# A change to a kernel

A Trainium2 kernel in raw Bass. Each change is traced through the code before it is run; then its result is given, and at the end why.

## The inputs

From the reference program:

~~~python
kernel_name = 'mk_flamingo_gated_d1_seqx_r8_9b323c'
~~~

The reference program's inputs, by name, type and shape:

~~~text
x: float32 [32, 64, 128]
ctx_1024: float32 [32, 64, 128]
mask_BxS2_bk0: bool [32, 64]
g_xattn: float32 [1]
g_ffn: float32 [1]
L0_xattn_g1: float32 [128]
L0_xattn_b1: float32 [128]
L0_xattn_g2: float32 [128]
L0_xattn_b2: float32 [128]
L0_xattn_Wq: float32 [128, 1024]
L0_xattn_Wkv: float32 [128, 2048]
L0_xattn_Wout: float32 [1024, 128]
L0_ffn_gate_w: float32 [8, 128]
L0_ffn_wi_gate: float32 [8, 512, 128]
L0_ffn_wi_up: float32 [8, 512, 128]
L0_ffn_wo: float32 [8, 128, 512]
~~~

## The kernel

This version passes the check below. Parts that the changes do not touch are left out, as marked.

~~~python
# ... lines 1 to 4 stand in the diff
F32R = mybir.dt.float32r
BF16 = mybir.dt.bfloat16
U32 = mybir.dt.uint32
I32 = mybir.dt.int32
U8 = mybir.dt.uint8
ALU = mybir.AluOpType
ACT = mybir.ActivationFunctionType
AX_X = mybir.AxisListType.X
P = 128
B, S, D = 32, 64, 128
HEADS, DH = 16, 64
EPS = 1e-5
E, F = 8, 512
TOP_K = 2
N = B * S
CAP = max(int(N / E * 1.25), 1)
ROWS = TOP_K * CAP
# ... lines 22 to 24 left out
GB = 4
NG = B // GB
HALVES = 2 * GB
PAIRS = 4
GT = GB * S
TC = GT // P
ROW = D + 1
EMPTY = float(1 << 22)
FC = F // P
# ... lines 34 to 45 stand in the diff
            return ctx.enter_context(nc.semaphore(name))
        x_flat = x.rearrange("b s d -> (b s) d")
# ... lines 48 to 52 left out
        before = sb("before", [P, P], BF16)
# ... lines 54 to 60 left out
        minus_half = sb("minus_half", [P, GB])
# ... lines 62 to 68 left out
        A = sb("A", [P, 2, HEADS, D], F32R)
        Bw = sb("Bw", [P, 2, HEADS, D], F32R)
        tok = sb("tok", [P, 2, GB, D])
        X = sb("X", [P, 2, 2, GB, D], F32R)
        XT = sb("XT", [P, 2, 2, GB, P], F32R)
        stats = sb("stats", [P, GB, 6])
        moments = sb("moments", [P, GB, 2])
        var_adj = sb("var_adj", [P, GB])
        rstd = sb("rstd", [P, GB])
        mask_u8 = sb("mask_u8", [1, 2, GT], U8)
        mask_g = sb("mask_g", [1, 2, GB, S], BF16)
# ... lines 80 to 107 left out
        ratio1 = sb("ratio1", [P, TC])
        wts = sb("wts", [P, TC, TOP_K])
        wts_g = sb("wts_g", [P, TC, TOP_K])
# ... lines 111 to 116 stand in the diff
            gate_sb = sb("gate_sb", [E, D], F32, first)
            w_t = sb("w_t", [P, 3 * HEADS // 2, P], F32, first)
        with ExitStack() as second:
            px = sb("px", [P, 2, 2, GB, HEADS, S], F32R, second)
            q = sb("q", [P, 2, 2, GB, HEADS, S], F32R, second)
        with ExitStack() as third:
            hid = sb("hid", [P, TOP_K, 2, FC, CAP], F32R, third)
            hid_full = sb("hid_full", [P, 4, CAP], F32, third)
            yet = sb("yet", [P, ROWS], F32, third)
            ye = sb("ye", [P, 2, SC, D], F32, third)
# ... lines 127 to 132 stand in the diff
        with ExitStack() as fourth:
            y_pick = sb("y_pick", [P, TOP_K, NT, D], F32, fourth)
            part = sb("part", [P, NT, D], F32, fourth)
# ... lines 136 to 138 left out
        tr_bank = bank("tr")
        px_bank = bank("pxb")
        q_bank = [bank("q0"), bank("q1")]
# ... lines 142 to 150 stand in the diff
        empty_ready, slots_empty = sem("empty_ready"), sem("slots_empty")
        const_step, consts = sem("const_step"), sem("consts")
        gate_copied, tanh_done = sem("gate_copied"), sem("tanh_done")
        wt_done, wt_copied = sem("wt_done"), sem("wt_copied")
        ab_done, ab_hi, ab_lo = sem("ab_done"), sem("ab_hi"), sem("ab_lo")
# ... lines 156 to 159 left out
        xt_done, xt_hi, xt_lo = sem("xt_done"), sem("xt_hi"), sem("xt_lo")
        q_done, q_hi, q_lo = sem("q_done"), sem("q_hi"), sem("q_lo")
# ... lines 162 to 165 left out
        px_done, px_hi, px_lo = sem("px_done"), sem("px_hi"), sem("px_lo")
# ... lines 167 to 172 left out
        slot_done = sem("slot_done")
# ... lines 174 to 177 left out
        turned, turned_hi, turned_lo, rows_done = sem("turned"), sem("turned_hi"), sem("turned_lo"), sem("rows_done")
# ... lines 179 to 203 left out
        TURN_AFTER = {0: 0, 1: 1, 2: 2, 5: 3, 6: 4}
        TURN_BANK = (tr_bank, r_bank, tr_bank, r_bank, tr_bank)
# ... lines 206 to 211 stand in the diff
        def turned_into(part, p, j):
            if j < 3:
                return flat(ewt[:, p, j, part])
            return xe_t[:, p, part, 0:512] if j == 3 else xe_t[:, p, part, 512:ROWS]
        def turn_bank(e, j):
            if isinstance(e, int) and e == 0:
                return (sc_bank[0], sc_bank[1], q_bank[0], r_bank, tr_bank)[j]
            return TURN_BANK[j]
        LAST = NG * HALVES
        block = ctx.enter_context(nc.Block())
        @block.sync
        def _(sp):
            def load_tok(n, p):
                sp.dma_start(tok[0:S, p], ctx_in[n * GB:(n + 1) * GB].rearrange("b s d -> s b d")).then_inc(in_tok[p], 16)
                sp.dma_start(tok[S:P, p], x[n * GB:(n + 1) * GB].rearrange("b s d -> s b d")).then_inc(in_tok[p], 16)
                sp.dma_start(mask_u8[:, p], mask[n * GB:(n + 1) * GB].rearrange("b s -> (b s)").unsqueeze(0)
                             ).then_inc(in_tok[p], 16)
            def load_resid(n, p):
                sp.dma_start(x1[:, p], x_flat[n * GT:(n + 1) * GT, :].rearrange("(c p) d -> p c d", p=P)
# ... lines 231 to 233 left out
            sp.dma_start(wkv_sb[:, 0:HEADS * DH], Wkv[:, 0:HEADS * DH]).then_inc(in_k, 16)
            for j, g in enumerate((g1, b1)):
                sp.dma_start(affine[0:S, j], g.partition_broadcast(S)).then_inc(in_affine, 16)
            for j, g in enumerate((g2, b2)):
                sp.dma_start(affine[S:P, j], g.partition_broadcast(S)).then_inc(in_affine, 16)
            sp.dma_start(wkv_sb[:, HEADS * DH:], Wkv[:, HEADS * DH:]).then_inc(in_v, 16)
# ... lines 240 to 253 left out
            def store_x1(n, p):
                sp.wait_ge(x1_done, n + 1)
                sp.dma_start(x1_tokens[n * GT:(n + 1) * GT, :].rearrange("(c p) d -> p c d", p=P), x1[:, p]
# ... lines 257 to 276 left out
            def load_inputs(e, p):
                sp.dma_start(xe[:, p], x_slots[bass.ds(e * ROWS, ROWS), :].rearrange("(c p) d -> p c d", p=P)
                             ).then_inc(in_xe[p], 16)
            sp.wait_ge(s_done, LAST)
# ... lines 281 to 311 left out
        def _(pool):
# ... lines 313 to 329 left out
            const(pool.memset(var_scale[S:P], 1.0 + EPS))
            const(pool.memset(var_eps[S:P], EPS * EPS))
# ... lines 332 to 350 left out
            def ln_rstd(n):
                pool.wait_ge(stats_step, n * 2 * GB + 2 * GB)
# ... lines 353 to 357 left out
            def ln_gain(n, p):
                pool.wait_ge(normed_done, n + 1)
                pool.tensor_tensor(tok[:, p], tok[:, p], affine[:, 0:1, :].broadcast_to((P, GB, D)),
                                   ALU.mult).then_inc(scaled_done, 1)
            def ln_shift(n, p):
                pool.wait_ge(scaled_done, n + 1)
                pool.tensor_tensor(tok[:, p], tok[:, p], affine[:, 1:2, :].broadcast_to((P, GB, D)),
# ... lines 365 to 381 left out
            def token_rstd(n):
                pool.wait_ge(t_stats_step, n * 2 * TC + 2 * TC)
                apart(pool)
                pool.tensor_scalar(t_var[:], t_moments[:, :, 1], EPS, None, ALU.add).then_inc(t_rstd_step, 1)
                pool.wait_ge(t_rstd_step, n * 2 + 1)
                pool.tensor_tensor(t_rstd[:], t_var[:], minus_half[:, 0:TC], ALU.pow).then_inc(t_rstd_step, 1)
            def number_tokens(n, p):
                pool.wait_ge(xn_free, n + 1)
                apart(pool)
                pool.tensor_copy(xn[:, p, :, D], token_f[:, bass.ds(n * TC, TC)]).then_inc(xn_done, 1)
            def count_tokens(n):
                pool.wait_ge(pos_done, n + 1)
                for c in range(TC):
                    pool.tensor_tensor(counts[:], counts[:], onehot[:, TOP_K * c:TOP_K * (c + 1), :].rearrange(
                        "p k e -> p (k e)"), ALU.add).then_inc(counts_step, 1)
                    pool.wait_ge(counts_step, n * TC + c + 2)
                pool.wait_ge(wts_done, n + 1)
                apart(pool)
                pool.tensor_copy(wts_all[:, bass.ds(n * TC, TC), :], wts_g[:]).then_inc(wts_kept, 1)
            def scatter(n, p, k):
                if k == 0:
                    pool.wait_ge(slot_done, n + 1)
                    apart(pool)
                for c in range(TC):
                    i = TOP_K * c + k
                    pool.indirect_dma_start(x_slots, bass.IndirectOffsetOnAxis(slot[:, p, i:i + 1], 0),
                                            xn[:, p, c], None, bounds_check=SLOTS - 1, oob_is_err=False
                                            ).then_inc(scattered[p], 16)
            def group(g, p, y, tail, ln, more):
                for i in range(HALVES):
                    normalise(g * HALVES + i, i)
                    if tail and i == 0:
                        token_rstd(g - 2)
                        number_tokens(g - 2, p)
                    if ln and i == 1:
                        ln_rstd(g + 2)
                    if more and i == 2:
# ... lines 419 to 422 left out
                        ln_shift(g + 2, p)
                    if tail and i == 5:
# ... lines 425 to 441 stand in the diff
                                   ALU.subtract).then_inc(hid_lo[0], 1)
            def send_rows(e, p, c):
                pool.indirect_dma_start(y_tokens, bass.IndirectOffsetOnAxis(row_i[:, p, c:c + 1], 0),
                                        ye[:, p, c], None, bounds_check=TOP_K * N - 1, oob_is_err=False
# ... lines 446 to 450 left out
            def expert(e, p, number):
                first = isinstance(e, int) and e == 0
                if not first:
                    if not (isinstance(e, int) and e == 1):
# ... lines 455 to 458 left out
                if not first:
# ... lines 460 to 474 left out
        def _(act):
            def copy_wt(k):
                act.wait_ge(wt_done, k + 1)
                act.copy(flat(w_t[:, 4 * k:4 * k + 4]), setup_banks[k][:]).then_inc(wt_copied, 1)
# ... lines 479 to 481 left out
            def X_round(n, p):
                if not (isinstance(n, int) and n < 2):
                    act.wait_ge(px_done, (n - 1) * HALVES)
                act.wait_ge(tok_done, n + 1)
                act.copy(X[:, p, 0], tok[:, p]).then_inc(X_hi, 1)
            def ab_round(k):
# ... lines 488 to 499 stand in the diff
            act.dma_start(gains[:, 0:1], g_xattn.partition_broadcast(P)).then_inc(in_small, 16)
            act.dma_start(gains[:, 1:2], g_ffn.partition_broadcast(P)).then_inc(in_small, 16)
            for k in range(4):
                ab_round(k)
            copy_wt(4)
# ... lines 505 to 515 stand in the diff
            def softmax(u, i, early):
                r = i % 2
                act.wait_ge(max_done, u + 1)
                if not early:
# ... lines 520 to 524 left out
            def probs_round(v, i, early):
                act.wait_ge(tr_done, v + 1)
                if not early:
                    act.wait_ge(px_done, v - 1)
                act.copy(probs_t[:, i % 2, 0], tr_bank[:]).then_inc(tr_hi, 1)
            def px_round(v, p, i):
                b, hf = divmod(i, 2)
                act.wait_ge(px_done, v + 1)
                act.copy(flat(px[:, p, 0, b, 8 * hf:8 * hf + 8]), px_bank[:]).then_inc(px_hi, 1)
            def copy_y(n):
                act.wait_ge(y_done, n + 1)
                act.copy(flat(yt[:]), y_bank[:, 0:GT]).then_inc(y_copied, 1)
            def copy_xnt(n):
                act.wait_ge(xnt_done, n + 1)
                act.copy(flat(xn_t[:]), r_bank[:, 0:GT]).then_inc(xnt_copied, 1)
# ... lines 540 to 542 left out
            def group(g, p, y, tail, ln, more):
                start = isinstance(g, int) and g == 0
                for i in range(HALVES):
                    u = g * HALVES + i
                    softmax(u, i, start and i < 2)
                    if ln and i == 7:
# ... lines 549 to 554 stand in the diff
                        px_round(u - 2, p if i >= 2 else 1 - p, (i - 2) % HALVES)
                    if not (start and i < 1):
                        probs_round(u - 1, (i - 1) % 2, start and i < 3)
                    if tail and i == 2:
# ... lines 559 to 579 stand in the diff
            turn_round(0, 0, 4)
            def hid_round(e, u):
                k, f = divmod(u, FC)
                act.wait_ge(hid_done, e * UNITS + u + 1)
                act.copy(hid[:, k, 0, f], hid_full[:, u % 4]).then_inc(hid_hi, 1)
            def copy_yet(e, k):
                act.wait_ge(yet_done, e * TOP_K + k + 1)
                act.copy(yet[:, k * CAP:(k + 1) * CAP], Y_BANK[k][:, 0:CAP]).then_inc(yet_copied, 1)
            def expert(e, p, number):
                first = isinstance(e, int) and e == 0
                for u in range(UNITS):
                    act.wait_ge(gu_done, e * UNITS + u + 1)
                    act.activation(silu[:, u % 2], sc_bank[u % 2][:, 0:CAP], ACT.Silu).then_inc(silu_done, 1)
                    if not (first and u == 0):
# ... lines 594 to 597 left out
                    if u == 2 and not first:
# ... lines 599 to 601 left out
                    if number is not None and u in TURN_AFTER:
                        turn_round(e + 1, 1 - p, TURN_AFTER[u])
# ... lines 604 to 607 left out
            for r in range(4):
                act.wait_ge(picked[r], 16 * TOP_K)
                for c in range(4 * r, 4 * r + 4):
                    act.activation(scaled[:, c], y_pick[:, 1, c], ACT.Copy, scale=wts_all[:, c, 1:2]
                                   ).then_inc(scaled2_done, 1)
        @block.tensor
        def _(pe):
            def product(o, w, v, n, start=True, stop=True, **kw):
                for t, (a, b) in enumerate(((0, 0), (0, 1), (1, 0))):
                    mm = pe.matmul(o, w(a), v(b), start=start and t == 0, stop=stop and t == 2, **kw)
                return mm
            def transpose_w(k):
                for j in range(4):
                    c = 4 * k + j
                    src = wq_sb[:, c * P:(c + 1) * P] if c < 8 else wkv_sb[:, (c - 8) * P:(c - 7) * P]
                    mm = pe.transpose(setup_banks[k][:, j * P:(j + 1) * P], src, ident[:])
                mm.then_inc(wt_done, 1)
            def transpose_tok(n, p, dst):
                pe.wait_ge(tok_done, n + 1)
                for b in range(GB):
                    mm = pe.transpose(dst[:, b * P:(b + 1) * P], tok[:, p, b], ident[:])
                mm.then_inc(xt_done, 1)
            def combine_weights(k):
                for j in range(4):
                    h = 8 * (k % 4 // 2) + 2 * j + k % 2
                    rows = slice(DH * (h % 2), DH * (h % 2) + DH)
                    if k < 4:
# ... lines 635 to 647 stand in the diff
            pe.wait_ge(in_q, 16)
            transpose_w(0)
            transpose_w(1)
# ... lines 651 to 654 left out
            for k in range(4):
                combine_weights(k)
# ... lines 657 to 660 left out
            pe.transpose(y_bank[:, 0:E], gate_sb[:], ident[0:E, 0:E]).then_inc(gate_done, 1)
            transpose_tok(0, 0, r_bank)
            pe.wait_ge(in_wout, 16)
# ... lines 664 to 679 stand in the diff
                    pe.wait_ge(mask_ready, g + 1)
                if i < 2:
                    pe.wait_ge(q_lo, g * 8 + 4 * i + 4)
                if not early:
                    pe.wait_ge(exp_done, (u - 1) * PAIRS)
                s = sc_bank[i % 2][:].rearrange("p (j k) -> p j k", j=PAIRS)
                pe.matmul(s[:, :, 0:S], ones[0:1, :], mask_g[:, p, b:b + 1].broadcast_to((1, PAIRS, S)),
                          start=True, stop=False, skip_group_check=True)
                for j in range(PAIRS):
                    h = 2 * (PAIRS * hf + j)
                    mm = product(s[:, j], lambda a: flat(q[:, p, a, b, h:h + 2]), lambda c: XT[:, p, c, b], P,
                                 start=False, stop=j == PAIRS - 1, skip_group_check=True)
                mm.then_inc(s_done, 1)
            def transpose_probs(v, i, early):
                pe.wait_ge(norm_done, v + 1)
                if not early:
                    pe.wait_ge(tr_lo, v)
                for j in range(PAIRS):
                    mm = pe.transpose(tr_bank[:, j * P:(j + 1) * P], probs[:, i % 2, j], ident[:])
                mm.then_inc(tr_done, 1)
            def mix(v, p, i, early):
                pe.wait_ge(tr_lo, v + 1)
                if i == 0:
                    pe.wait_ge(X_lo, 1 if early else mix_group[0] + 1)
                if not early:
                    pe.wait_ge(px_lo, v)
                product(px_bank[:], lambda a: X[:, p, a, i // 2], lambda b: probs_t[:, i % 2, b], 512
# ... lines 707 to 714 stand in the diff
                                 start=h == 0, stop=h == HEADS - 1)
                if h1 == HEADS:
                    mm.then_inc(y_done, 1)
            def transpose_y(n):
                pe.wait_ge(y_copied, n + 2)
                for c in range(TC):
                    mm = pe.transpose(r_bank[:, c * P:(c + 1) * P], yt[:, c], ident[:])
                mm.then_inc(yt_done, 1)
            def transpose_xn(n, p):
                pe.wait_ge(xn_done, n * (TC + 1) + TC + 1)
                for c in range(TC):
                    mm = pe.transpose(r_bank[:, c * P:(c + 1) * P], xn[:, p, c, 0:D], ident[:])
                mm.then_inc(xnt_done, 1)
            def route_logits(n):
                pe.wait_ge(xnt_copied, n + 1)
                for c in range(TC):
                    mm = pe.matmul(r_bank[:, c * E:(c + 1) * E], xn_t[:, c], gate_t[:], start=True, stop=True)
                mm.then_inc(logits_done, 1)
            def positions(n):
                pe.wait_ge(onehot_done, n + 1)
                pe.wait_ge(counts_step, n * TC + 1)
                for c in range(TC):
                    o = r_bank[:, 64 + c * TOP_K * E:64 + (c + 1) * TOP_K * E]
                    hot = [flat(onehot[:, TOP_K * a:TOP_K * (a + 1)]) for a in range(c + 1)]
                    pe.matmul(o, before[:], hot[c], start=True, stop=False)
                    for a in range(c):
                        pe.matmul(o, ones[:], hot[a], start=False, stop=False)
                    mm = pe.matmul(o, ones[:], counts[:], start=False, stop=True)
                mm.then_inc(pos_done, 1)
            def group(g, p, y, tail, ln, more):
                start = isinstance(g, int) and g == 0
                for i in range(HALVES):
                    u = g * HALVES + i
                    mix_group[0] = g
                    scores(g, p, u, i, start and i < 2)
                    if ln and i == 7:
                        if tail:
                            pe.wait_ge(slot_done, g - 1)
                        transpose_tok(g + 2, p, r_bank)
                    if more:
# ... lines 755 to 760 stand in the diff
                        transpose_y(g - 2)
                    if tail and i == 2:
                        transpose_xn(g - 2, p)
                    if tail and i == 3:
# ... lines 765 to 785 stand in the diff
                        pe.wait_ge(turned_lo, e * TURNS + max(j - 1, 0))
                    elif not (isinstance(e, int) and e == 1):
                        pe.wait_ge(ye_copied, (e - 2) * 2 + j - 2)
                    else:
                        pe.wait_ge(turned_lo, e * TURNS + j - 1)
                if j == 0:
                    pe.wait_ge(in_ew[p], number * 48)
                if j == 3:
                    pe.wait_ge(in_xe[p], number * 16)
                chunks = (ew[:, p, j, c] for c in range(FC)) if j < 3 else (
                    xe[:, p, c, 0:D] for c in range((j - 3) * 4, min(SC, (j - 2) * 4)))
# ... lines 797 to 808 stand in the diff
            turn(0, 0, 3, 1)
            turn(0, 0, 4, 1)
            def gate_up(e, p, u):
                k, f = divmod(u, FC)
                if not (isinstance(e, int) and e == 0 and u < 2):
                    pe.wait_ge(hid_done, e * UNITS + u - 1)
                for j, b in enumerate((sc_bank[u % 2], q_bank[u % 2])):
                    mm = product(b[:, 0:CAP], lambda a: ewt[:, p, j, a, f],
                                 lambda c: xe_t[:, p, c, k * CAP:(k + 1) * CAP], CAP)
                mm.then_inc(gu_done, 1)
            def down(e, p, k, f):
                pe.wait_ge(hid_lo[k], e * FC + f + 1)
                if f == 0 and not (isinstance(e, int) and e == 0):
                    pe.wait_ge(yet_copied, e * TOP_K + k - 1)
                mm = product(Y_BANK[k][:, 0:CAP], lambda a: ewt[:, p, 2, a, f], lambda b: hid[:, k, b, f], CAP,
                             start=f == 0, stop=f == FC - 1)
                if f == FC - 1:
                    mm.then_inc(yet_done, 1)
            def turn_back(e, piece, last=False):
# ... lines 828 to 831 left out
                for c in range(4 * piece, min(SC, 4 * piece + 4)):
                    mm = pe.transpose(BACK_BANK[piece][:, c % 4 * P:(c % 4 + 1) * P], yet[:, c * P:(c + 1) * P],
                                      ident[:])
                mm.then_inc(ye_done, 1)
            def expert(e, p, number):
                first = isinstance(e, int) and e == 0
                pe.wait_ge(turned_lo, e * TURNS + TURNS)
                for u in range(UNITS):
# ... lines 840 to 842 left out
                    elif not first:
                        down(e - 1, 1 - p, 1, FC - 2 + u)
                    if number is not None and u in TURN_AFTER:
                        turn(e + 1, 1 - p, TURN_AFTER[u], number)
                    if u in (3, 4) and not first:
# ... lines 848 to 854 left out
        def _(dve):
            def ln_stats(n, p, loads):
                dve.wait_ge(in_tok[p], loads * 48)
                for b in range(GB):
                    dve.bn_stats(stats[:, b], tok[:, p, b]).then_inc(stats_step, 1)
                dve.wait_ge(stats_step, n * 2 * GB + GB)
                if not isinstance(n, int):
                    apart(dve)
                for b in range(GB):
                    dve.bn_aggr(moments[:, b], stats[:, b]).then_inc(stats_step, 1)
            def ln_normalise(n, p):
                dve.wait_ge(rstd_step, n * 2 + 2)
                for b in range(GB):
# ... lines 868 to 870 left out
            def rest(out_lo, full, hi, wait_for, value, done, scale=None):
                dve.wait_ge(wait_for, value)
                if scale is None:
                    dve.tensor_tensor(out_lo, full, hi.bitcast(F32), ALU.subtract).then_inc(done, 1)
                else:
                    dve.scalar_tensor_tensor(out_lo, full, scale, hi.bitcast(F32), ALU.mult, ALU.subtract
                                             ).then_inc(done, 1)
            def xt_rest(n, p, src):
                rest(flat(XT[:, p, 1]), src[:], flat(XT[:, p, 0]), xt_hi, n + 1, xt_lo)
            def group_mask(n, p):
                dve.tensor_scalar(mask_g[:, p].rearrange("a b s -> a (b s)"), mask_u8[:, p], MASKED, MASKED,
                                  ALU.mult, ALU.subtract).then_inc(mask_ready, 1)
            def q_rest(n, p, k):
# ... lines 884 to 897 stand in the diff
            ln_normalise(0, 0)
            for k in range(4):
                ab_rest(k)
# ... lines 901 to 914 stand in the diff
                dve.wait_ge(s_done, u + 1)
                if not early:
# ... lines 917 to 922 left out
            def px_rest(v, p, i):
                b, hf = divmod(i, 2)
                rest(flat(px[:, p, 1, b, 8 * hf:8 * hf + 8]), px_bank[:], flat(px[:, p, 0, b, 8 * hf:8 * hf + 8]),
                     px_hi, v + 1, px_lo)
            def probs_rest(v, i):
                rest(probs_t[:, i % 2, 1], tr_bank[:], probs_t[:, i % 2, 0], tr_hi, v + 1, tr_lo)
            def residual(n, p, nh):
                dve.wait_ge(yt_done, n + 1)
                dve.wait_ge(in_resid[p], nh * 16 + 16)
                dve.scalar_tensor_tensor(flat(x1[:, p]), r_bank[:, 0:GT], tanhs[:, 0:1], flat(x1[:, p]),
                                         ALU.mult, ALU.add).then_inc(x1_done, 1)
                dve.wait_ge(x1_done, n + 1)
                for c in range(TC):
                    dve.bn_stats(t_stats[:, c], x1[:, p, c]).then_inc(t_stats_step, 1)
                dve.wait_ge(t_stats_step, n * 2 * TC + TC)
                apart(dve)
                for c in range(TC):
                    dve.bn_aggr(t_moments[:, c], t_stats[:, c]).then_inc(t_stats_step, 1)
            def token_norm(n, p):
                dve.wait_ge(t_rstd_step, n * 2 + 2)
                dve.wait_ge(xn_free, n + 1)
                for c in range(TC):
                    dve.tensor_scalar(xn[:, p, c, 0:D], x1[:, p, c], t_moments[:, c, 0:1], t_rstd[:, c:c + 1],
                                      ALU.subtract, ALU.mult).then_inc(xn_done, 1)
            ROUTE = 6
            def route(n):
                done = [0]
                def step(*several):
                    for ins in several:
                        ins.then_inc(route_step, 1)
                        done[0] += 1
                    dve.wait_ge(route_step, n * ROUTE + done[0])
                dve.wait_ge(logits_done, n + 1)
                step(dve.tensor_copy(flat(logits[:]), r_bank[:, 0:TC * E]))
                apart(dve)
                step(*(dve.max(top[:, c], logits[:, c]) for c in range(TC)))
                dve.tensor_tensor(gap[:], top[:, :, 1], top[:, :, 0], ALU.subtract).then_inc(gap_done, 1)
                step(*(dve.max_index(top_i[:, c], top[:, c], logits[:, c]) for c in range(TC)))
                step(dve.tensor_copy(choice[:].rearrange("p (c k) -> p c k", k=TOP_K), top_i[:, :, 0:TOP_K]))
                dve.wait_ge(counts_step, n * TC + 1)
                dve.tensor_tensor(onehot[:], iota_e[:].unsqueeze(1).broadcast_to((P, TC * TOP_K, E)),
                                  choice[:].unsqueeze(2).broadcast_to((P, TC * TOP_K, E)), ALU.is_equal
                                  ).then_inc(onehot_done, 1)
                assert done[0] == ROUTE
            PLACE = 9
            def place(n, p):
                done = [0]
                def step(*several):
                    for ins in several:
                        ins.then_inc(place_step, 1)
                        done[0] += 1
                    dve.wait_ge(place_step, n * PLACE + done[0])
                dve.wait_ge(ratio_done, n + 1)
                dve.wait_ge(pos_done, n + 1)
                step(dve.tensor_tensor(placed[:], r_bank[:, 64:64 + TC * TOP_K * E].rearrange(
                         "p (c e) -> p c e", e=E), onehot[:], ALU.mult),
                     dve.tensor_scalar(ratio1[:], ratio[:], 1.0, None, ALU.add),
                     dve.scalar_tensor_tensor(base[:], choice[:], float(ROWS), k_offset[:], ALU.mult, ALU.add))
                step(dve.tensor_reduce(pos[:], placed[:], AX_X, ALU.add),
                     dve.reciprocal(wts[:, :, 0], ratio1[:]))
                step(dve.tensor_tensor(base_k[:], base[:], pos[:], ALU.add),
                     dve.tensor_scalar(valid[:], pos[:], float(CAP), None, ALU.is_lt),
                     dve.tensor_tensor(wts[:, :, 1], ratio[:], wts[:, :, 0], ALU.mult))
                step(dve.scalar_tensor_tensor(moved[:], base_k[:], float(-SLOTS), valid[:], ALU.add, ALU.mult))
                dve.tensor_scalar(slot[:, p], moved[:], float(SLOTS), None, ALU.add).then_inc(slot_done, 1)
                dve.wait_ge(wts_kept, n + 1)
                dve.tensor_scalar(wts_g[:], wts[:], tanhs[:, 1:2], None, ALU.mult).then_inc(wts_done, 1)
                assert done[0] == PLACE
# ... lines 991 to 993 left out
            def group(g, p, y, tail, ln, more):
                start = isinstance(g, int) and g == 0
                gh = g // 2 if isinstance(g, int) else half[0]
                for i in range(HALVES):
                    u = g * HALVES + i
                    row_recip(u, i)
                    if ln and i == 7:
# ... lines 1001 to 1006 stand in the diff
                        row_max(u + 1, i + 1, start and i < 1)
                    if not (start and i < 1):
                        probs_rest(u - 1, i - 1)
                    if tail and i == 0:
# ... lines 1011 to 1016 stand in the diff
                        group_mask(g + 1, 1 - p)
                    if tail and i == 3:
                        route(g - 2)
                    if ln and i == 2:
                        ln_normalise(g + 2, p)
                    if tail and i == 5:
                        place(g - 2, p)
# ... lines 1024 to 1026 left out
            with dve.Fori(1, NG // 2 - 1) as it:
                half[0] = it
                group(it * 2, 0, True, True, True, True)
# ... lines 1030 to 1050 stand in the diff
            turn_rest(0, 0, 4)
            def hidden_rest(e, f):
                rest(hid[:, 1, 1, f], hid_full[:, f], hid[:, 1, 0, f], hid_hi, e * UNITS + FC + f + 1, hid_lo[1])
            def copy_rows(e, p, piece):
                dve.wait_ge(ye_done, e * 2 + piece + 1)
                dst = flat(ye[:, p, 4 * piece:min(SC, 4 * piece + 4)])
                dve.tensor_copy(dst, BACK_BANK[piece][:, 0:dst.shape[1]]).then_inc(ye_copied, 1)
            def expert(e, p, number):
                first = isinstance(e, int) and e == 0
                for u in range(UNITS):
# ... lines 1061 to 1063 left out
                    dve.tensor_tensor(hid_full[:, u % 4], silu[:, u % 2], q_bank[u % 2][:, 0:CAP], ALU.mult
                                      ).then_inc(hid_done, 1)
                    if u == 0 and not first:
# ... lines 1067 to 1069 left out
                    if u == 3 and not first and not (isinstance(e, int) and e == 1):
                        dve.wait_ge(ye_free, e - 1)
                    if u in (3, 4) and not first:
                        copy_rows(e - 1, 1 - p, u - 3)
                    if number is not None and u in TURN_AFTER:
                        turn_rest(e + 1, 1 - p, TURN_AFTER[u])
                if not first:
                    dve.wait_ge(ye_free, e)
                dve.tensor_tensor(row_i[:, p], xe[:, p, :, D], row_offset[:], ALU.add).then_inc(rows_done, 1)
# ... lines 1079 to 1094 left out
def kernel(**inputs):
    import numpy as _np
    import concourse.bacc as _bacc
    from concourse import mybir as _mybir
    from concourse.bass_utils import run_bass_kernel_spmd as _run
    nc = _bacc.Bacc("TRN2", target_bir_lowering=False, num_devices=1)
    arrays, args = {}, []
    for name in _INS:
        a = _np.ascontiguousarray(inputs[name])
        arrays[f"in_{name}_dram"] = a
        args.append(nc.dram_tensor(f"in_{name}_dram", a.shape, _mybir.dt.from_np(a.dtype), kind="ExternalInput").ap())
# ... lines 1106 to 1109 left out
~~~

## The check

Each version is built for the chip and then run in the instruction-level simulator with its race detector on. The run must end, and the outputs must be finite and agree with the reference within bounds. A version can fail by a data race, a semaphore race, a deadlock, NaN or inf, wrong values, a read of memory that it has not written, or a refusal by the build. The simulator fills memory that was never written with NaN and refuses most reads of bytes that still belong to an earlier tile.

## Change 1, to the kernel above

~~~diff
--- before.py
+++ after.py
@@ -1,4 +1,5 @@
 from contextlib import ExitStack
+import numpy as np
 import concourse.bass as bass
 from concourse import mybir
 F32 = mybir.dt.float32
@@ -34,12 +35,15 @@
 SC = ROWS // P
 NT = N // P
 HEADS_OF_SLOT = {2: (0, 3), 3: (3, 6), 4: (6, 9), 5: (9, 12), 6: (12, 14), 7: (14, 16)}
+HEADS_OF_SLOT_LAST = {2: (0, 4), 3: (4, 8), 4: (8, 12), 5: (12, 16)}
 assert ROWS % P == 0 and CAP <= 512 and NG % 2 == 0
 def flamingo_block(nc, x, ctx_in, mask, g_xattn, g_ffn, g1, b1, g2, b2, Wq, Wkv, Wout,
                    gate_w, wi_gate, wi_up, wo, out):
     with ExitStack() as ctx:
         def sb(name, shape, dt=F32, scope=ctx):
             return scope.enter_context(nc.sbuf_tensor(name, shape, dt))
+        def bytes_of(buffers):
+            return sum(4 * int(np.prod(b.shape[1:])) for b in buffers)
         def bank(name):
             return ctx.enter_context(nc.psum_tensor(name, [P, 512], F32))
         def sem(name):
@@ -111,6 +115,7 @@
         wts_all = sb("wts_all", [P, NT, TOP_K])
         row_i = sb("row_i", [P, 2, SC], U32)
         with ExitStack() as first:
+            sb("px_of_parity_0", [P, 2, GB, HEADS, S], F32R, first)
             wq_sb = sb("wq_sb", [P, HEADS * DH], F32, first)
             wkv_sb = sb("wkv_sb", [P, 2 * HEADS * DH], F32, first)
             wout_sb = sb("wout_sb", [P, HEADS // 2, D], F32, first)
@@ -127,6 +132,9 @@
             silu = sb("silu", [P, 2, CAP], F32, third)
             xe_t = sb("xe_t", [P, 2, 2, SC * P], F32R, third)
             xe = sb("xe", [P, 2, SC, ROW], F32, third)
+            px_bytes = 2 * 2 * GB * HEADS * S * 4
+            used = (hid, hid_full, yet, ye, silu, xe_t, xe)
+            sb("rest_of_px", [P, px_bytes - bytes_of(used)], U8, third)
             ewt = sb("ewt", [P, 2, 3, 2, FC, P], F32R, third)
             ew = sb("ew", [P, 2, 3, FC, P], F32, third)
             x1_all = sb("x1_all", [P, NT, D], F32, third)
@@ -142,9 +150,6 @@
         y_bank = bank("yb")
         r_bank = bank("rb")
         setup_banks = [sc_bank[0], sc_bank[1], tr_bank, px_bank, q_bank[0], q_bank[1]]
-        SETUP_ORDER = (("queries", 0), ("queries", 1), ("output weights", 4), ("output weights", 5),
-                       ("queries", 2), ("queries", 3), ("output weights", 6), ("output weights", 7),
-                       ("queries", 4), ("queries", 5), ("queries", 6), ("queries", 7))
         in_q, in_k, in_v, in_wout, in_affine, in_small = sem("in_q"), sem("in_k"), sem("in_v"), sem("in_wout"), sem("in_affine"), sem("in_small")
         in_tok = [sem("in_tok0"), sem("in_tok1")]
         in_resid = [sem("in_resid0"), sem("in_resid1")]
@@ -206,6 +211,12 @@
         BACK_BANK = (r_bank, tr_bank)
         Y_BANK = (px_bank, y_bank)
         UNITS = TOP_K * FC
+        def query_bank(n, k):
+            if isinstance(n, int) and n == 0:
+                return (q_bank[0], q_bank[1], tr_bank, px_bank)[k % 4]
+            return q_bank[k % 2]
+        def weight_bank(k):
+            return setup_banks[k] if k < 4 else (y_bank, r_bank)[k % 2]
         def flat(ap):
             names = "abcdef"[:ap.ndim - 1]
             return ap.rearrange(f"p {' '.join(names)} -> p ({' '.join(names)})")
@@ -425,17 +436,22 @@
                         count_tokens(g - 2)
                     if tail and i == 6:
                         scatter(g - 2, p, 0)
+                    if not more and i == 6:
+                        token_rstd(g - 1)
+                        number_tokens(g - 1, 1 - p)
                     if tail and i == 7:
                         scatter(g - 2, p, 1)
                 if y and not tail:
                     pool.wait_ge(slots_empty, 32)
             schedule(pool, group)
-            for n in (NG - 2, NG - 1):
-                token_rstd(n)
-                number_tokens(n, n % 2)
-                count_tokens(n)
-                scatter(n, n % 2, 0)
-                scatter(n, n % 2, 1)
+            count_tokens(NG - 2)
+            scatter(NG - 2, 0, 0)
+            token_rstd(NG - 1)
+            number_tokens(NG - 1, 1)
+            scatter(NG - 2, 0, 1)
+            count_tokens(NG - 1)
+            scatter(NG - 1, 1, 0)
+            scatter(NG - 1, 1, 1)
             def hidden_rest(e, f):
                 pool.wait_ge(hid_hi, e * UNITS + f + 1)
                 pool.tensor_tensor(hid[:, 0, 1, f], hid_full[:, f], hid[:, 0, 0, f].bitcast(F32),
@@ -488,12 +504,12 @@
                 act.wait_ge(ab_done, k + 1)
                 h0 = 8 * (k % 4 // 2) + k % 2
                 dst = (A if k < 4 else Bw)[:, 0, h0:h0 + 7:2]
-                act.activation(dst, setup_banks[k % 4][:].rearrange("p (h d) -> p h d", h=4), ACT.Copy,
+                act.activation(dst, weight_bank(k)[:].rearrange("p (h d) -> p h d", h=4), ACT.Copy,
                                scale=SCALE if k < 4 else 1.0).then_inc(ab_hi, 1)
             def q_round(n, p, k):
                 act.wait_ge(q_done, n * 8 + k + 1)
                 act.copy(q[:, p, 0, :, 2 * k:2 * k + 2, :].rearrange("p b h s -> p h b s"),
-                         q_bank[k % 2][:].rearrange("p (h b s) -> p h b s", h=2, b=GB)).then_inc(q_hi, 1)
+                         query_bank(n, k)[:].rearrange("p (h b s) -> p h b s", h=2, b=GB)).then_inc(q_hi, 1)
             for k in range(4):
                 copy_wt(k)
             act.dma_start(gate_sb[:], gate_w).then_inc(in_small, 16)
@@ -505,11 +521,8 @@
             copy_wt(5)
             X_round(0, 0)
             xt_round(0, 0, r_bank)
-            for what, k in SETUP_ORDER:
-                if what == "queries":
-                    q_round(0, 0, k)
-                else:
-                    ab_round(k)
+            for k in range(8):
+                q_round(0, 0, k)
             xt_round(1, 1, y_bank)
             act.wait_ge(in_small, 48)
             act.activation(tanhs[:], gains[:], ACT.Tanh).then_inc(tanh_done, 1)
@@ -549,6 +562,8 @@
                         xt_round(g + 2, p, r_bank)
                     if more:
                         q_round(g + 1, 1 - p, i)
+                    if start and i < 4:
+                        ab_round(4 + i)
                     if more and i == 1:
                         X_round(g + 1, 1 - p)
                     if not (start and i < 2):
@@ -559,21 +574,22 @@
                         copy_xnt(g - 2)
                     if tail and i == 4:
                         gate_ratio(g - 2)
-                    if y and i == 7:
+                    if y and i == (7 if more else 5):
                         copy_y(g - 1)
             schedule(act, group)
-            px_round(LAST - 2, 1, HALVES - 2)
-            probs_round(LAST - 1, 1, False)
-            px_round(LAST - 1, 1, HALVES - 1)
             def turn_round(e, p, j):
                 act.wait_ge(turned, e * TURNS + j + 1)
                 dst = turned_into(0, p, j)
                 act.copy(dst, turn_bank(e, j)[:, 0:dst.shape[1]]).then_inc(turned_hi, 1)
+            px_round(LAST - 2, 1, HALVES - 2)
+            probs_round(LAST - 1, 1, False)
             copy_xnt(NG - 2)
+            px_round(LAST - 1, 1, HALVES - 1)
+            turn_round(0, 0, 0)
             gate_ratio(NG - 2)
+            turn_round(0, 0, 1)
             copy_y(NG - 1)
-            for j in range(3):
-                turn_round(0, 0, j)
+            turn_round(0, 0, 2)
             copy_xnt(NG - 1)
             gate_ratio(NG - 1)
             turn_round(0, 0, 3)
@@ -635,13 +651,15 @@
                         lhs, rhs = w_t[rows, h // 2], w_t[rows, 8 + h // 2]
                     else:
                         lhs, rhs = w_t[rows, 16 + h // 2], wout_sb[rows, h // 2]
-                    mm = pe.matmul(setup_banks[k % 4][:, j * P:(j + 1) * P], lhs, rhs, start=True, stop=True)
+                    mm = pe.matmul(weight_bank(k)[:, j * P:(j + 1) * P], lhs, rhs, start=True, stop=True)
                 mm.then_inc(ab_done, 1)
-            def project(n, p, k, fresh=False):
-                if not fresh:
+            def project(n, p, k):
+                if not (isinstance(n, int) and n == 0):
                     pe.wait_ge(q_lo, n * 8 + k - 1)
+                elif k >= 4:
+                    pe.wait_ge(q_lo, k - 3)
                 for h in (2 * k, 2 * k + 1):
-                    mm = product(q_bank[k % 2][:, (h % 2) * GT:(h % 2 + 1) * GT], lambda a: A[:, a, h],
+                    mm = product(query_bank(n, k)[:, (h % 2) * GT:(h % 2 + 1) * GT], lambda a: A[:, a, h],
                                  lambda b: XT[:, p, b, :, S:P], GT)
                 mm.then_inc(q_done, 1)
             pe.wait_ge(const_step, 4)
@@ -664,16 +682,11 @@
             pe.wait_ge(wt_copied, 6)
             pe.wait_ge(ab_lo, 4)
             pe.wait_ge(xt_lo, 1)
-            for what, k in SETUP_ORDER:
-                if what == "queries":
-                    project(0, 0, k, fresh=k < 2)
-                else:
-                    pe.wait_ge(ab_lo, k - 3)
-                    combine_weights(k)
+            for k in range(8):
+                project(0, 0, k)
             pe.wait_ge(gate_copied, 1)
             transpose_tok(1, 1, y_bank)
             pe.wait_ge(consts, 1)
-            pe.wait_ge(ab_lo, 8)
             def scores(g, p, u, i, early):
                 b, hf = divmod(i, 2)
                 if i == 0:
@@ -707,8 +720,10 @@
                         ).then_inc(px_done, 1)
             mix_group = [0]
             def out_heads(n, p, h0, h1):
+                early = isinstance(n, int) and n == NG - 1 and h1 <= HEADS // 2
+                if h0 == 0 or (h0 == HEADS // 2 and not early):
+                    pe.wait_ge(px_lo, n * HALVES + HALVES - early)
                 if h0 == 0:
-                    pe.wait_ge(px_lo, n * HALVES + HALVES)
                     pe.wait_ge(y_copied, n + 1)
                 for h in range(h0, h1):
                     mm = product(y_bank[:, 0:GT], lambda a: Bw[:, a, h], lambda b: px[:, p, b, :, h], GT,
@@ -755,6 +770,9 @@
                         if i == 0:
                             pe.wait_ge(xt_lo, g + 2)
                         project(g + 1, 1 - p, i)
+                    if start and i < 4:
+                        pe.wait_ge(xt_lo, 2) if i < 2 else pe.wait_ge(ab_lo, 3 + i)
+                        combine_weights(4 + i)
                     if tail and i == 0:
                         if isinstance(g, int) and g == NG - 1:
                             pass
@@ -765,21 +783,17 @@
                         route_logits(g - 2)
                     if tail and i == 5:
                         positions(g - 2)
-                    if y and i >= 2:
-                        out_heads(g - 1, 1 - p, *HEADS_OF_SLOT[i])
+                    heads = HEADS_OF_SLOT if more else HEADS_OF_SLOT_LAST
+                    if y and i in heads:
+                        out_heads(g - 1, 1 - p, *heads[i])
+                    if not more and i == 6:
+                        pe.wait_ge(slot_done, g - 1)
+                        transpose_y(g - 1)
                     if not (start and i < 2):
                         mix(u - 2, p if i >= 2 else 1 - p, (i - 2) % HALVES, start and i == 2)
                     if not (start and i < 1):
                         transpose_probs(u - 1, i - 1, start and i == 1)
             schedule(pe, group)
-            transpose_y(NG - 2)
-            mix(LAST - 2, 1, HALVES - 2, False)
-            transpose_probs(LAST - 1, 1, False)
-            transpose_xn(NG - 2, 0)
-            mix(LAST - 1, 1, HALVES - 1, False)
-            route_logits(NG - 2)
-            out_heads(NG - 1, 1, 0, HEADS)
-            positions(NG - 2)
             def turn(e, p, j, number):
                 if not (isinstance(e, int) and e == 0):
                     if j < 3:
@@ -797,12 +811,21 @@
                 for c, chunk in enumerate(chunks):
                     mm = pe.transpose(turn_bank(e, j)[:, c * P:(c + 1) * P], chunk, ident[:])
                 mm.then_inc(turned, 1)
+            mix(LAST - 2, 1, HALVES - 2, False)
+            transpose_probs(LAST - 1, 1, False)
+            transpose_xn(NG - 2, 0)
+            out_heads(NG - 1, 1, 0, HEADS // 2)
+            mix(LAST - 1, 1, HALVES - 1, False)
+            route_logits(NG - 2)
             turn(0, 0, 0, 1)
+            out_heads(NG - 1, 1, HEADS // 2, 3 * HEADS // 4)
+            positions(NG - 2)
+            turn(0, 0, 1, 1)
+            out_heads(NG - 1, 1, 3 * HEADS // 4, HEADS)
+            turn(0, 0, 2, 1)
             pe.wait_ge(slot_done, NG - 1)
             transpose_y(NG - 1)
-            turn(0, 0, 1, 1)
             transpose_xn(NG - 1, 1)
-            turn(0, 0, 2, 1)
             route_logits(NG - 1)
             positions(NG - 1)
             pe.wait_ge(slot_done, NG)
@@ -884,14 +907,14 @@
                 dve.wait_ge(q_hi, n * 8 + k + 1)
                 for h in (2 * k, 2 * k + 1):
                     ins = dve.tensor_tensor(q[:, p, 1, :, h, :],
-                                            q_bank[k % 2][:, (h % 2) * GT:(h % 2 + 1) * GT].rearrange(
+                                            query_bank(n, k)[:, (h % 2) * GT:(h % 2 + 1) * GT].rearrange(
                                                 "p (b s) -> p b s", b=GB),
                                             q[:, p, 0, :, h, :].bitcast(F32), ALU.subtract)
                 ins.then_inc(q_lo, 1)
             def ab_rest(k):
                 dst = A if k < 4 else Bw
                 h0 = 8 * (k % 4 // 2) + k % 2
-                rest(dst[:, 1, h0:h0 + 7:2], setup_banks[k % 4][:].rearrange("p (h d) -> p h d", h=4),
+                rest(dst[:, 1, h0:h0 + 7:2], weight_bank(k)[:].rearrange("p (h d) -> p h d", h=4),
                      dst[:, 0, h0:h0 + 7:2], ab_hi, k + 1, ab_lo, SCALE if k < 4 else None)
             ln_stats(0, 0, 1)
             group_mask(0, 0)
@@ -901,14 +924,11 @@
             dve.wait_ge(gate_done, 1)
             dve.tensor_copy(gate_t[:], y_bank[:, 0:E]).then_inc(gate_copied, 1)
             xt_rest(0, 0, r_bank)
-            for what, k in SETUP_ORDER:
-                if what == "queries":
-                    q_rest(0, 0, k)
-                else:
-                    ab_rest(k)
-                if (what, k) == ("queries", 1):
+            for k in range(8):
+                q_rest(0, 0, k)
+                if k == 1:
                     ln_stats(1, 1, 1)
-                if (what, k) == ("queries", 3):
+                if k == 3:
                     ln_normalise(1, 1)
             xt_rest(1, 1, y_bank)
             def row_max(u, i, early):
@@ -1001,6 +1021,8 @@
                         xt_rest(g + 2, p, r_bank)
                     if more:
                         q_rest(g + 1, 1 - p, i)
+                    if start and i < 4:
+                        ab_rest(4 + i)
                     if not (start and i < 2):
                         px_rest(u - 2, p if i >= 2 else 1 - p, (i - 2) % HALVES)
                     if not (not more and i == 7):
@@ -1011,6 +1033,10 @@
                         residual(g - 2, p, gh - 1)
                     if tail and i == 1:
                         token_norm(g - 2, p)
+                    if not more and i == 6:
+                        residual(g - 1, 1 - p, NG // 2 - 1)
+                    if not more and i == 7:
+                        token_norm(g - 1, 1 - p)
                     if ln and i == 1:
                         ln_stats(g + 2, p, gh + 2)
                     if more and i == 3:
@@ -1030,21 +1056,19 @@
                 group(it * 2 + 1, 1, True, True, True, True)
             group(NG - 2, 0, True, True, False, True)
             group(NG - 1, 1, True, True, False, False)
-            residual(NG - 2, 0, NG // 2 - 1)
-            px_rest(LAST - 2, 1, HALVES - 2)
-            probs_rest(LAST - 1, 1)
-            token_norm(NG - 2, 0)
-            px_rest(LAST - 1, 1, HALVES - 1)
-            route(NG - 2)
-            place(NG - 2, 0)
             def turn_rest(e, p, j):
                 dst, hi = turned_into(1, p, j), turned_into(0, p, j)
                 rest(dst, turn_bank(e, j)[:, 0:dst.shape[1]], hi, turned_hi, e * TURNS + j + 1, turned_lo)
+            px_rest(LAST - 2, 1, HALVES - 2)
+            probs_rest(LAST - 1, 1)
+            px_rest(LAST - 1, 1, HALVES - 1)
+            route(NG - 2)
             turn_rest(0, 0, 0)
+            place(NG - 2, 0)
+            turn_rest(0, 0, 1)
             residual(NG - 1, 1, NG // 2 - 1)
-            turn_rest(0, 0, 1)
+            turn_rest(0, 0, 2)
             token_norm(NG - 1, 1)
-            turn_rest(0, 0, 2)
             route(NG - 1)
             place(NG - 1, 1)
             turn_rest(0, 0, 3)
~~~

### Trace

1. Hunks in order.
 - numpy import. `HEADS_OF_SLOT_LAST`. `bytes_of`.
 - `px_of_parity_0` placed ahead of `wq_sb` in scope `first`; `rest_of_px` (U8) placed ahead of `ewt` in scope `third`.
 - `SETUP_ORDER` dropped. `query_bank` gives group 0's queries the banks q0, q1, tr, pxb; `weight_bank` gives weights 4..7 the banks yb, rb.
 - Pool: `token_rstd(6)` and `number_tokens(6)` move into slot 6 of group 7; the tail is interleaved.
 - ACT, PE, DVE: `ab` rounds 4..7 move into group 0; group 7 ends `out_heads(6)` at slot 5 and gets `transpose_y(6)`, `residual(6)` and `token_norm(6)`; the tail mixes `out_heads(7)` with the turns.
 - Removed waits: `ab_lo` 8, the `ab_lo` waits of the setup loop, the `q_lo` waits of its queries 2 and 3, and the full `px_lo` wait at h0 = 0 for n = 7.

2. Scope `first`. The placeholder is 2·4·16·64·4 = 32768 B. wq 4096, wkv 8192, wout 4096, gate 512 and w_t 12288 add 29184, ending at 61952. `px` spans 0..65536 and `q` starts at 65536. So the setup weights lie only in px parity 1 (32768..65536). Do weights die while still needed in group 0? Group 0 writes `px[:, 0]` only. Parity 1 is first written by `px_round` in group 1, slot 2, which waits `px_done` 9. PE raises that after `combine_weights(7)`, and matmuls complete in program order. The weights outlive their reads, and `q` writes in setup touch none of them.

3. Scope `third`. CAP = 320, ROWS = 640, SC = 5. hid 20480, hid_full 5120, yet 2560, ye 5120, silu 2560, xe_t 10240, xe 5160: 51240. 65536 − 51240 = 14296 for `rest_of_px`, so `ewt` starts at 65536, or slightly later if the allocator pads. ewt 24576, ew 12288 and x1_all 8192 end at 110592, below the 131072 of `second`, so the peak does not grow. Every tensor in `used` is 4 bytes per element, as `bytes_of` assumes. Now `ew` and `ewt` cover only `q`, whose last readers are the scores; `sp.wait_ge(s_done, LAST)` precedes the loads. `turn_round(0, 0, 0)` follows PE's later transposes. So `px` may still be read by `out_heads(7)` while `ewt` fills. `xe_t` lies over px, but its turns 3 and 4 come after the last `out_heads`.

4. Setup projections. k = 0, 1 use q0, q1 after `wt_copied` 6. k = 2, 3 use tr, pxb, last holding weights 2 and 3; `ab_lo` 4 was waited. k = 4..7 wait `q_lo` k−3 = 1..4, exactly the previous user of each bank, and `q_rest` follows `q_hi`, so the ACT read is covered too. Group 1's `project(1, 1, 0)` waits `q_lo` 7, while q0's last use needs 5. Can `transpose_probs(0)` hit tr early, given it skips `tr_lo`? At slot 1, `scores` first waits `q_lo` 8, so k = 6 and k = 7 have left tr and pxb. `mix(0)` in slot 2 is later still.

5. Weights 4..7. k = 4 → yb, 5 → rb, 6 → yb, 7 → rb. Slots 0, 1 wait `xt_lo` 2, so yb is past `xt_rest(1, 1, y_bank)` and rb is past xt 0. Slots 2, 3 wait `ab_lo` 5 and 6, meaning rests 4 and 5 are done. PE, ACT and DVE all place query work before weight work in a slot, so no cycle arises.

6. Who keeps `transpose_tok(2, 0, r_bank)` at group 0, slot 7 from overwriting weight 7? PE slot 6 ran `mix(4)`, waiting `px_lo` 4, raised by `px_rest(3)` at DVE slot 5, after `ab_rest(7)` at slot 3. The queue is strict FIFO per the Trainium skill's PSUM page, and slot 6's `q_lo` 13 gives the same order. `out_heads(0)` in group 1 waits `px_lo` 8, also after `ab_rest(7)`, so dropping `ab_lo` 8 leaves both `Bw` and yb ordered.

7. `out_heads` waits. For (7, 0, 8) `early` is true: `px_lo` 63, so v ≤ 62 rests are done. v = 62 is b = 3, hf = 0, heads 0..7; v = 63 writes only heads 8..15. So all heads read are complete. (8, 12) is not early and waits 64. In the loop `early` is False, so a register expression minus False is minus 0; `False` is a Python int. Accumulation in yb starts at h = 0 and no other matmul group enters yb between the pieces. `y_copied` 8 means copy_y(6) was done, counting one initial increment that is not printed; the unchanged waits n+1 and n+2 imply it.

8. Group 7. Heads (0,4)..(12,16) end at slot 5, and `copy_y(6)` is at ACT slot 5. PE slot 6 waits `slot_done` 6, so `place(5)` at DVE slot 5 has finished reading rb, then `transpose_y(6)`. DVE slot 6 runs `residual(6, 0, 3)`, needing `in_resid[0]` 64; the former call used the same numbers. Pool slot 6 runs `token_rstd(6)`, waiting `t_stats_step` 28; DVE slot 7 runs `token_norm(6)`, waiting `t_rstd_step` 14. Could Pool block `normalise(63)` and so stop DVE? Beside `in_resid[0]` 64, residual 6 needs PE's slot 6 work and, through `row_max(63)` ahead of it on DVE, `scores(63)` at the start of PE's slot 7, and `transpose_probs(61)` needs `normalise(61)` from slot 5. `normalise(62)` precedes `scatter(5, 1, 0)`. No cycle appears. `t_moments` is safe: `token_norm(5)` precedes `residual(6)` on DVE after `t_rstd_step` 12, and the wait for `x1_done` 7 in `residual(6)` covers those DVE reads before `bn_aggr` writes. The incrementer of `xn_free` is not printed.

9. Tail. PE: mix 62, probs 63, `transpose_xn(6)`, heads 0–8, mix 63, logits 6, turn 0, heads 8–12, positions 6, turn 1, heads 12–16, turn 2. ACT takes copy_xnt 6 before px_round 63, matching. `transpose_xn(6)` waits `xn_done` 21, which includes `token_norm(6)`, so rb has been read by the residual. Turn 0 writes sc0 after `transpose_probs(62)`'s `norm_done` 63; turn 1 writes sc1 after 64; turn 2 writes q0, long read. DVE: route 6, turn_rest 0, place 6 (gate_ratio 6 and positions 6 come first elsewhere), turn_rest 1, residual 7. Residual 7 needs copy_y(7), which ACT issues after turn_round 1, and PE's turn 2 waits on no rest for e = 0. It drains.

10. Pool tail: `count_tokens(6)` takes `pos_done` 7 from `positions(6)` and `wts_done` 7 from `place(6)`, `scatter(6, 0, 0)` takes `slot_done` 7, then `token_rstd(7)` needs residual 7, which does not wait for the second scatter. `number_tokens(7)` writes xn parity 1, whose earlier scatters were issued in group 7. `place(7)` waits `wts_kept` 8 from `count_tokens(6)`. `counts_step` 15 for `positions(7)` also follows it. Turn 0 now precedes positions 6, so the `ew` load must not depend on that; `s_done` 64 is the printed gate, other sync lines are hidden.

11. Weighing. No printed line yields an unordered access or a cycle. The riskiest new access is `transpose_tok(2, 0, r_bank)` after weight 7, closed by `pe.wait_ge(px_lo, v)` in `mix`. Second is the early half of `out_heads(7)`, closed by `HALVES - early` matching hf = 0. The residue of doubt lies in the hidden sync queue. The forecast is a pass.

Verdict before the run: it passes the check (chance of passing: 86 in 100).

### Result

The version passed the check.

## Why change 1 passed

A near version failed with a data race:

~~~text
RaceCondition: Single-core race (core 0)
READ(px) without proper synchronization with prior op WRITE(ewt) which is Activation instruction #503, but this READ is only synchronized with Activation instructions through #502.
Prior Instruction I-1759 : ACT TensorCopy wait:S[turned]>=1 out=[dt.float32r@ewt_set:[[6144, 128], [1, 512]]] in=[dt.float32@sc0_set:[[512, 128], [1, 512]]]  update:S[turned_hi]++1
Current Instruction I-4311 :  PE Matmult out=[dt.float32@yb_set:[[512, 128], [1, 256]]] in=[dt.float32r@px_set+12800:[[16384, 128], [1024, 4], [1, 64]], dt.float32r@Bw_set+1024:[[4096, 128], [1, 128]]] start_tensor_calc=False stop_tensor_calc=False tile_size=(128, 128) tile_position=(0, 0) 
~~~

From that version to this one:

~~~diff
--- before.py
+++ after.py
@@ -1,3 +1,4 @@
 from contextlib import ExitStack
+import numpy as np
 import concourse.bass as bass
 from concourse import mybir
@@ -42,4 +43,6 @@
         def sb(name, shape, dt=F32, scope=ctx):
             return scope.enter_context(nc.sbuf_tensor(name, shape, dt))
+        def bytes_of(buffers):
+            return sum(4 * int(np.prod(b.shape[1:])) for b in buffers)
         def bank(name):
             return ctx.enter_context(nc.psum_tensor(name, [P, 512], F32))
@@ -130,4 +133,7 @@
             xe_t = sb("xe_t", [P, 2, 2, SC * P], F32R, third)
             xe = sb("xe", [P, 2, SC, ROW], F32, third)
+            px_bytes = 2 * 2 * GB * HEADS * S * 4
+            used = (hid, hid_full, yet, ye, silu, xe_t, xe)
+            sb("rest_of_px", [P, px_bytes - bytes_of(used)], U8, third)
             ewt = sb("ewt", [P, 2, 3, 2, FC, P], F32R, third)
             ew = sb("ew", [P, 2, 3, FC, P], F32, third)
~~~

The weakest place is the new tail order. `turn(0, 0, 0, 1)` now precedes `out_heads(NG - 1, 1, HEADS // 2, 3 * HEADS // 4)`, so ACT fills `ewt` while PE still reads `px`. No semaphore makes that write wait for those reads. Only addresses keep them apart: `sb("rest_of_px", [P, px_bytes - bytes_of(used)], U8, third)`. The seven buffers in `used` total 51240 B and `px` is 65536 B, so the pad is 14296 B and `ewt` starts past `px`, over `q`.

The near version lacks that pad. Counting from the start of `px`, and with no allocator padding, `ewt` begins at 51240. Turn 0 writes 512 fp32 elements, bytes 51240 to 53288. The message's PE read starts at element 12800, byte 51200: parity 1, low part, head 8, the first head of that `out_heads` call; `Bw_set+1024` is also head 8. Its first 64 elements end at 51456, inside the write. I-1759 is the ACT copy out of `sc0_set` that raises `turned_hi`, which is `turn_round(0, 0, 0)`; I-4311 reads `px` unordered after it.

The rule comes from the code and the message: buffers of successive scopes share bytes, so an early write needs either a wait or disjoint bytes.

On a chip. No chip run of this version is shown, and a pass in the simulator leaves that open.

The trace in hindsight. The forecast was right. Step 3 decided it: it added up 51240 and 14296, put `ewt` at 65536, and said that `px` may still be read by `out_heads(7)` while `ewt` fills. The near version's race is what that placement prevents. Step 11 named `transpose_tok(2, 0, r_bank)` as the riskiest access instead of this overlay, a matter of ranking. Step 7's initial `y_copied` increment, step 8's `xn_free`, and the sync queue in steps 10 and 11 rested on left-out lines; the pass settles those doubts for the simulator only.

To carry over. When reads of an old buffer are moved later than writes into a buffer of a following scope, add up both byte ranges. If they meet, find a wait that orders the pair; if they are kept apart by a pad, check that the pad reaches the old buffer's end.
